# A change to a kernel

A Trainium2 kernel in raw Bass. Each change is traced through the code before it is run; then its result is given, and at the end why.

## The inputs

The reference program's inputs, by name, type and shape:

~~~text
x: float32 [32, 64, 512]
ctx_4096: float32 [32, 64, 512]
mask_1x1xSxS2_ff0: float32 [1, 1, 64, 64]
g_xattn: float32 [1]
g_ffn: float32 [1]
L0_xattn_Wq: float32 [4096, 512]
L0_xattn_Wk: float32 [1024, 512]
L0_xattn_Wv: float32 [1024, 512]
L0_xattn_Wo: float32 [512, 4096]
L0_xattn_q_norm_w: float32 [128]
L0_xattn_k_norm_w: float32 [128]
L0_ffn_gate_w: float32 [16, 512]
L0_ffn_w_gate_up: float32 [16, 256, 512]
L0_ffn_w_down: float32 [16, 512, 128]
L0_ffn_shared_w_gate_up: float32 [1024, 512]
L0_ffn_shared_w_down: float32 [512, 512]
~~~

## The kernel

This version passes the check below. Parts that the changes do not touch are left out, as marked.

~~~python
from contextlib import ExitStack
import numpy as np
import concourse.bass as bass
from concourse import mybir
F32 = mybir.dt.float32
F32R = mybir.dt.float32r
BF16 = mybir.dt.bfloat16
I32 = mybir.dt.int32
U32 = mybir.dt.uint32
ALU = mybir.AluOpType
ACT = mybir.ActivationFunctionType
AX = mybir.AxisListType.X
P = 128
B, S, D = 32, 64, 512
T = B * S
KD = D // P
H, KVH, HD = 32, 8, 128
HG = H // KVH
NT = T // P
CT = 2 * P
NC = T // CT
CB = CT // S
STEPS = KVH * NC
E, EI = 16, 128
SI = 512
NB = (2 * T + E * (P - 1)) // P + 1
NBX = NB + 2
EPS = 1e-5
KV_PIECES = ((0, 1024), (1024, 2048), (2048, 4096), (4096, 6144), (6144, 8192))
def build(nc, x, ctxT, wk, wv, w_att, w_shd, mask, g_x, g_f, q_w, k_w, gate, w_gu, w_dn, out):
    kbuf = nc.dram_tensor("kbuf", [STEPS, P, CT], F32, kind="Internal").ap()
    vbuf = nc.dram_tensor("vbuf", [STEPS, P, CT], F32, kind="Internal").ap()
    h2buf = nc.dram_tensor("h2buf", [T, D], F32, kind="Internal").ap()
    ybuf = nc.dram_tensor("ybuf", [NB * P, D], F32, kind="Internal").ap()
    slotbuf = nc.dram_tensor("slotbuf", [NB * P, 1], I32, kind="Internal").ap()
# ... lines 36 to 39 left out
    with ExitStack() as ctx:
        def sb(name, shape, dt=F32, stack=ctx):
            return stack.enter_context(nc.sbuf_tensor(name, shape, dt))
        def sem(name):
            return ctx.enter_context(nc.semaphore(name))
# ... lines 45 to 60 left out
        acc = sb("acc", [P, NT, D])
        accf = acc[:].rearrange("p n d -> p (n d)")
        with ExitStack() as a:
            hT = sb("hT", [P, NC, 2, KD, CT], F32R, a)
        wgu = sb("wgu", [P, E, KD * 2 * EI])
        with ExitStack() as a:
            W = [[sb(f"w{p}{'hl'[q]}", [P, 4096], F32R, a) for q in range(2)] for p in range(2)]
# ... lines 68 to 137 left out
        nb3 = sb("nb3", [P, NT])
        graw = sb("graw", [P, KD * E])
        with ExitStack() as a:
            g_hl = sb("g_hl", [P, KD, P], F32R, a)
        with ExitStack() as a:
            xg = [sb(f"xg{q}", [P, D], F32, a) for q in range(2)]
# ... lines 144 to 151 left out
        PS = [ctx.enter_context(nc.psum_tensor(f"ps{q}", [P, 512], F32)) for q in range(8)]
        setup_in, ident_ok, pool_const, const_act, const_dve = (
            sem("setup_in"), sem("ident_ok"), sem("pool_const"), sem("const_act"), sem("const_dve"))
        ctx_in, x_in, k_stored, v_stored = sem("ctx_in"), sem("x_in"), sem("k_stored"), sem("v_stored")
        kvw_in = [sem(f"kvw_in{q}") for q in range(len(KV_PIECES))]
# ... lines 157 to 159 left out
        v_done, v_evac, kT_done, kT_evac = sem("v_done"), sem("v_evac"), sem("kT_done"), sem("kT_evac")
        ln_st, ln_mv, ln_var, ln_rt, h_done, hT_done, hT_hi, hT_lo = (
            sem("ln_st"), sem("ln_mv"), sem("ln_var"), sem("ln_rt"), sem("h_done"), sem("hT_done"),
            sem("hT_hi"), sem("hT_lo"))
        w0_in, w_hi, w_lo, acc_zero = sem("w0_in"), sem("w_hi"), sem("w_lo"), sem("acc_zero")
        wr_in, kt_in, vt_in = sem("wr_in"), sem("kt_in"), sem("vt_in")
        q_done, q_copy, q_sq, ss_done, q_var, q_rt = (
# ... lines 167 to 178 left out
        shd_in, shd_hi, shd_lo = sem("shd_in"), sem("shd_hi"), sem("shd_lo")
        g_in, g_hi_ok, g_lo_ok, lg_done, lg_evac, lgt_done = (
            sem("g_in"), sem("g_hi_ok"), sem("g_lo_ok"), sem("lg_done"), sem("lg_evac"), sem("lgt_done"))
        tri_ok, rank_out = sem("tri_ok"), sem("rank_out")
        rt_sub, rt_exp, rt_dve, rank_in, rank_done, slot_ok = (
# ... lines 184 to 200 left out
        def _(sp):
            for s in (v_stored, k_stored, *y_st, *h2_stored):
                sp.sem_inc(s, 16)
            sp.dma_start(craw[:], ctxT[0]).then_inc(ctx_in, 16)
            for z, (c0, c1) in enumerate(KV_PIECES):
                if z == 3:
                    sp.dma_start(xt[0][:], x[0]).then_inc(x_in, 16)
                src = (wk, wv)[c0 // 4096][:, c0 % 4096:c0 % 4096 + c1 - c0]
                sp.dma_start(accf[:, c0:c1], src).then_inc(kvw_in[z], 16)
            sp.dma_start(qkw[:, 0:1], q_w).then_inc(setup_in, 16)
            sp.dma_start(qkw[:, 1:2], k_w).then_inc(setup_in, 16)
            for j, g in enumerate((g_x, g_f)):
                sp.dma_start(gcol[:, j:j + 1], g.to_broadcast([P, 1])).then_inc(setup_in, 16)
            for j in range(2):
                sp.dma_start(maskb[j * S:(j + 1) * S, :], mask).then_inc(setup_in, 16)
            for n in range(NT):
                if n + 1 < NT:
                    if n >= 1:
                        sp.wait_ge(h_done, n)
                    sp.wait_ge(x_in, 16 * (n + 1))
                    sp.dma_start(xt[(n + 1) % 2][:], x[n + 1]).then_inc(x_in, 16)
                if n % 2 == 0:
                    c = n // 2 + 1
                    sp.wait_ge(ctx_hi, c)
                    sp.wait_ge(ctx_lo, c)
                    sp.dma_start(craw[:], ctxT[c % NC]).then_inc(ctx_in, 16)
                if n == 1:
                    sp.wait_ge(kvw_lo, 3)
                    sp.dma_start(accf[:, 0:4096].rearrange("p (s n) -> p s n", s=NC),
                                 w_att[0:NC].rearrange("s p n -> p s n")).then_inc(w0_in, 16)
                sp.wait_ge(v_evac, 2 * n + 4)
                sp.dma_start(v_st[n // 2, n % 2], vo[:].rearrange("p (g t) -> p g t", g=KVH)).then_inc(v_stored, 16)
                sp.wait_ge(kT_evac, 2 * n + 4)
                sp.dma_start(k_st[n // 2, n % 2], ko[:]).then_inc(k_stored, 16)
            sp.wait_ge(v_stored, 16 * NT + 16)
            sp.wait_ge(k_stored, 16 * NT + 16)
            sp.wait_ge(w_hi, 8)
            sp.wait_ge(w_lo, 8)
            sp.dma_start(kt[:].rearrange("p b t -> p (b t)"), kbuf[0]).then_inc(kt_in, 16)
            sp.dma_start(vt[:].rearrange("p b t -> p (b t)"), vbuf[0]).then_inc(vt_in, 16)
            sp.dma_start(graw[:], gate).then_inc(g_in, 16)
            def next_loads(i, x_tiles=None):
                sp.wait_ge(s_done, i + 1)
                sp.dma_start(kt[:].rearrange("p b t -> p (b t)"), kbuf[i + 1]).then_inc(kt_in, 16)
                sp.wait_ge(v_split, 2 * i + 2)
                sp.dma_start(vt[:].rearrange("p b t -> p (b t)"), vbuf[i + 1]).then_inc(vt_in, 16)
                if x_tiles is not None:
                    x_tiles()
                sp.wait_ge(w_hi, i + 8)
                sp.wait_ge(w_lo, i + 8)
                sp.dma_start(wraw[:], w_att[i + NC]).then_inc(wr_in, 16)
            with sp.Fori(0, STEPS - NC) as i:
                next_loads(i)
            next_loads(STEPS - NC)
            sp.dma_start(xt3[0][:], x[0]).then_inc(x3_in[0], 16)
            sp.dma_start(xt3[1][:], x[1]).then_inc(x3_in[1], 16)
            next_loads(STEPS - NC + 1)
            with sp.Fori(0, NC - 3) as t:
                def x_tiles():
                    for q in range(2):
                        sp.wait_ge(x1_done, 2 * t + 1 + q)
                        sp.dma_start(xt3[q][:], x[2 * t + 2 + q]).then_inc(x3_in[q], 16)
                next_loads(t + STEPS - NC + 2, x_tiles)
            sp.wait_ge(w_hi, STEPS + 7)
            sp.wait_ge(w_lo, STEPS + 7)
            sp.dma_start(wraw[:], w_att[STEPS - 1 + NC]).then_inc(wr_in, 16)
            sp.wait_ge(pT_done, STEPS)
            sp.dma_start(draw[:], w_shd).then_inc(shd_in, 16)
            sp.dma_start(slotbuf.rearrange("(p b) o -> p (b o)", p=P), zi[:]).then_inc(zero_st, 16)
            for n in range(2 * (NC - 2), NT):
                sp.wait_ge(x1_done, n - 1)
                sp.dma_start(xt3[n % 2][:], x[n]).then_inc(x3_in[n % 2], 16)
            for q in range(4):
                sp.wait_ge(h2_done, q + 1)
                sp.dma_start(h2_t[q], h2[q][:]).then_inc(h2_stored[q], 16)
            with sp.Fori(0, NT // 4 - 1) as m:
                for q in range(4):
                    sp.wait_ge(h2_act, 4 * m + q + 1)
# ... lines 279 to 284 left out
            def load_gate_up(c):
                sp.wait_ge(gu_done, 8 * c + 8)
                sp.dma_start(wgu[:, bass.ds(4 * c, 4), :],
                             w_gu[bass.ds(4 * c, 4)].rearrange("e p n -> p e n")).then_inc(wgu_in, 16)
            with sp.Fori(0, 3) as c:
                load_gate_up(c)
            sp.wait_ge(scat, 16 * 2 * NT)
            sp.dma_start(srow[:], slotbuf.rearrange("(b p) o -> b (p o)", p=P)).then_inc(srow_in, 16)
            load_gate_up(3)
            with sp.Fori(0, NB // 2) as bb:
                for q in range(2):
                    b = 2 * bb + q
                    sp.wait_ge(ye_ok, b + 3)
                    sp.dma_start(y_t[b], ye[q][:]).then_inc(y_st[q], 16)
            with sp.Fori(0, NT) as n:
                sp.wait_ge(add2, n + 1)
                sp.dma_start(out[n], acc[:, n, :]).then_inc(out_st, 16)
            sp.wait_ge(out_st, 16 * NT)
            sp.wait_ge(wdn_in, 16)
            sp.wait_ge(wgu_in, 64)
        @block.gpsimd
        def _(pool):
            pool.memset(mhalf[:], -0.5).then_inc(pool_const, 1)
            pool.memset(ident[:], 0.0).then_inc(ident_ok, 1)
            pool.wait_ge(ident_ok, 1)
            pool.affine_select(out=ident[:], in_=ident[:], compare_op=ALU.not_equal, fill=1.0, base=0,
                               pattern=[[-1, P]], channel_multiplier=1).then_inc(ident_ok, 1)
            pool.memset(zi[:], 0).then_inc(pool_const, 1)
            pool.memset(sidx[:], 0).then_inc(pool_const, 1)
            pool.memset(ones[:], 1.0).then_inc(pool_const, 1)
            pool.memset(onesb[:], 1.0).then_inc(pool_const, 1)
            pool.memset(tri[:], 1.0).then_inc(pool_const, 1)
            pool.wait_ge(pool_const, 6)
            pool.affine_select(out=tri[:], in_=tri[:], compare_op=ALU.is_gt, fill=0.0, base=0,
                               pattern=[[1, P]], channel_multiplier=-1).then_inc(pool_const, 1)
            pool.iota(iota_e[:], pattern=[[1, E]], base=0, channel_multiplier=0,
                      allow_small_or_imprecise_dtypes=True).then_inc(pool_const, 1)
            pool.iota(iota_b[:], pattern=[[1, NBX]], base=0, channel_multiplier=0,
                      allow_small_or_imprecise_dtypes=True).then_inc(pool_const, 1)
            pool.iota(tok[:], pattern=[[P, NT]], base=0, channel_multiplier=1).then_inc(pool_const, 1)
            pool.wait_ge(pool_const, 10)
            with pool.Fori(0, NT) as n:
                pool.wait_ge(ln_var, n + 1)
                pool.tensor_tensor(rs1[:], ve1[:], mhalf[:, 0:1], ALU.pow).then_inc(ln_rt, 1)
                pool.wait_ge(k_var, n + 1)
                pool.tensor_tensor(kr[:], kv_[:], mhalf[:, 0:KVH], ALU.pow).then_inc(k_rt, 1)
            pool.wait_ge(kvw_lo, len(KV_PIECES))
            pool.memset(accf[:, 4096:8192], 0.0).then_inc(acc_zero, 1)
            pool.wait_ge(w_hi, 8)
            pool.wait_ge(w_lo, 8)
            pool.wait_ge(v_stored, 16 * NT + 16)
            pool.wait_ge(k_stored, 16 * NT + 16)
            pool.memset(onec[:], 1.0).then_inc(acc_zero, 1)
            for t in (ah, al):
                pool.memset(t[:, 1].rearrange("p h b s -> p (h b s)").bitcast(F32), 0.0).then_inc(acc_zero, 1)
            pool.memset(accf[:, 0:4096], 0.0).then_inc(acc_zero, 1)
            def split_squares(j):
                flat = lambda t: t.rearrange("p b h s -> p (b h s)")
                part = [flat(sqb[:, z, 0]) for z in range(3)]
                pool.wait_ge(q_sq, 2 * j + 1)
                pool.wait_ge(sq_b1, 2 * j + 1)
                pool.tensor_tensor(flat(sq[:, 0]), flat(sq[:, 0]), part[0], ALU.subtract).then_inc(sq_pool, 1)
                pool.wait_ge(sq_pool, 3 * j + 1)
                pool.sem_inc(pool_mark, 1)
                pool.tensor_copy(part[1], flat(sq[:, 0])).then_inc(sq_pool, 1)
                pool.wait_ge(sq_pool, 3 * j + 2)
                pool.tensor_tensor(part[2], flat(sq[:, 0]), part[1], ALU.subtract).then_inc(sq_pool, 1)
            def inverse_root(j):
                pool.wait_ge(q_var, j + 1)
                pool.tensor_tensor(qr[:], qv[:], mhalf[:, 0:8], ALU.pow).then_inc(q_rt, 1)
            with pool.Fori(0, STEPS) as j:
                split_squares(j)
                inverse_root(j)
                pool.wait_ge(vt_in, 16 * j + 16)
                pool.wait_ge(pv_done, 2 * j + 2)
                pool.sem_inc(pool_mark, 1)
                pool.tensor_copy(vhl[0][:], vt[:]).then_inc(v_split, 1)
                pool.wait_ge(v_split, 2 * j + 1)
                pool.tensor_tensor(vhl[1][:], vt[:], vhl[0][:], ALU.subtract).then_inc(v_split, 1)
            for z in range(2):
                ts = slice(z * 8, z * 8 + 8)
                pool.wait_ge(var3, z + 1)
                pool.tensor_tensor(rs3[:, ts], ve3[:, ts], mhalf[:, 0:8], ALU.pow).then_inc(rt3, 1)
            pool.wait_ge(shd_hi, 1)
            pool.wait_ge(o_done, 2 * STEPS + 1)
            pool.tensor_tensor(W[1][0][:, 2048:4096], draw[:], W[1][0][:, 0:2048], ALU.subtract).then_inc(shd_lo, 1)
            pool.wait_ge(slot_ok, 1)
            pool.wait_ge(zero_st, 16)
            for s in range(2):
                for n in range(NT):
                    pool.indirect_dma_start(slotbuf, bass.IndirectOffsetOnAxis(sli[:, s, n:n + 1], 0),
                                            tok[:, n:n + 1], None).then_inc(scat, 16)
            pool.wait_ge(sidx_ok, 1)
            for q in range(4):
                pool.wait_ge(h2_stored[q], 16 * (NT // 4) + 16)
            with pool.Fori(0, NBX // 2) as m:
                for q in range(2):
                    b = 2 * m + q
                    pool.wait_ge(xgT_done, b + 1)
                    pool.tensor_copy(icur[q][:], sidx[:, bass.ds(b, 1)]).then_inc(ic_ok, 1)
                    pool.wait_ge(ic_ok, b + 1)
                    pool.sem_inc(pool_mark, 1)
                    pool.indirect_dma_start(xg[q][:], None, h2buf,
                                            bass.IndirectOffsetOnAxis(icur[q][:, 0:1], 0)).then_inc(xg_in[q], 16)
            pool.wait_ge(y_st[0], 16 * (NB // 2) + 16)
            pool.wait_ge(y_st[1], 16 * (NB // 2) + 16)
            for n in range(NT):
                if n >= 4:
                    pool.wait_ge(add2, n - 3)
                for s, (y, y_in) in enumerate(((y1, y1_in), (y2, y2_in))):
                    pool.indirect_dma_start(y[n % 4][:], None, ybuf,
                                            bass.IndirectOffsetOnAxis(sli[:, s, n:n + 1], 0)).then_inc(y_in[n % 4], 16)
        def pv_view(bp, b2):
            return PS[4 + b2][:, bp * 256:(bp + 1) * 256].rearrange("p (h s) -> p h s", s=S)
        def split_product(pe, dst, l_hi, l_lo, r_hi, r_lo, first, last):
            pe.matmul(dst, l_hi, r_lo, start=first, stop=False)
            pe.matmul(dst, l_lo, r_hi, start=False, stop=False)
            return pe.matmul(dst, l_hi, r_hi, start=False, stop=last)
        @block.tensor
        def _(pe):
# ... lines 405 to 408 left out
            def kv_half(j, cp, tt):
                for k in range(KD):
                    if j == 0 and k % 2 == 0:
                        pe.wait_ge(kvw_lo, k // 2 + 1)
                    w = slice((j % 2) * 2048 + k * 512, (j % 2) * 2048 + (k + 1) * 512)
                    ts = slice(tt * P, (tt + 1) * P)
                    mm = split_product(pe, PS[j][:], c_hi[cp][:, k, ts], c_lo[cp][:, k, ts],
                                       W[j // 2][0][:, w], W[j // 2][1][:, w], k == 0, k == KD - 1)
                return mm
            with pe.Fori(0, NC // 2) as m:
                for cp in range(2):
                    for tt in range(2):
# ... lines 421 to 444 left out
            def q_head(hp, h, chunk, w):
                for k in range(KD):
                    c0 = k * 512 + (2 * hp + h) * P
                    hc = [hT[:, bass.ds(chunk, 1), x_, k, :].rearrange("p a t -> p (a t)") for x_ in range(2)]
                    mm = split_product(pe, PS[hp][:, h * CT:(h + 1) * CT], w[0][:, c0:c0 + P],
                                       w[1][:, c0:c0 + P], hc[0], hc[1], k == 0, k == KD - 1)
                return mm
            def scores(j):
                pe.wait_ge(q_copy, 2 * j + 2)
                pe.wait_ge(kt_in, 16 * j + 16)
                for hp in range(2):
                    for b in range(CB):
                        for h in range(2):
                            mm = pe.matmul(PS[3][h * S:(h + 1) * S, (CB * hp + b) * S:(CB * hp + b + 1) * S],
                                           qs[:, hp, b, h], kt[:, b, :], start=True, stop=True)
                mm.then_inc(s_done, 1)
            def q_sums(j):
                pe.wait_ge(sq_pool, 3 * j + 3)
                pe.wait_ge(sq_b1, 2 * j + 2)
                pe.wait_ge(sq_b2, j + 1)
                pe.wait_ge(sq_b3, j + 1)
                for hp in range(2):
                    for b in range(CB):
                        for z in range(3):
                            mm = pe.matmul(PS[2][:, CB * hp + b:CB * hp + b + 1],
                                           sqb[:, z, hp, b].rearrange("p h s -> p (h s)"), onec[:],
                                           start=(z == 0), stop=(z == 2))
                mm.then_inc(ss_done, 1)
            def project_out(bp, w_o, heads):
                for h in heads:
                    c0 = 2048 + h * 512
                    lh, ll = (t[:, bp, h].rearrange("p b s -> p (b s)") for t in (ah, al))
                    mm = split_product(pe, PS[6 + bp][:], lh, ll, w_o[0][:, c0:c0 + 512],
                                       w_o[1][:, c0:c0 + 512], h == 0, h == HG - 1)
                if heads[-1] == HG - 1:
                    mm.then_inc(o_done, 1)
            def transpose_probs(i):
                for m in range(4):
                    if m % 2 == 0:
                        pe.wait_ge(p_ready, 2 * i + 1 + m // 2)
                    src = pb[:, CB * (m // 2) + 2 * (m % 2):CB * (m // 2) + 2 * (m % 2) + 2, :]
                    mm = pe.transpose(PS[2 + m % 2][:, m // 2 * P:(m // 2 + 1) * P], src.rearrange("p b s -> p (b s)"), ident[:])
                mm.then_inc(pT_done, 1)
# ... lines 488 to 501 left out
            def step(i, chunk_q, w_q, w_o, w_before, q_ready, o_ready):
                if q_ready is not None:
                    pe.wait_ge(w_lo, q_ready)
                pe.wait_ge(sq_b1, 2 * i + 1)
                q_head(0, 0, chunk_q, w_q)
# ... lines 507 to 516 left out
                project_out(1, w_before, (3,))
                pe.wait_ge(w_lo, o_ready)
                pe.wait_ge(a_hi, 4 * i + 6)
                pe.wait_ge(a_lo, 4 * i + 6)
                pe.wait_ge(acc_done, 2 * i + 2)
                project_out(0, w_o, (0, 1, 2, 3))
            pe.wait_ge(w_lo, 4)
            for hp in range(2):
                q_head(hp, 0, 0, W[0])
                q_head(hp, 1, 0, W[0]).then_inc(q_done, 1)
            scores(0)
            pe.wait_ge(acc_zero, 4)
            q_sums(0)
            def group(i0, p, last=False):
                step(i0, 1, W[p], W[p], W[1 - p], None, i0 + 8)
                with pe.Fori(0, NC - 2) as t:
                    step(i0 + 1 + t, t + 2, W[p], W[p], W[p], None, i0 + 8)
                if not last:
                    step(i0 + NC - 1, 0, W[1 - p], W[p], W[p], i0 + 12, i0 + 8)
            with pe.Fori(0, KVH // 2 - 1) as gg:
                for p in range(2):
                    group(2 * NC * gg + NC * p, p)
# ... lines 539 to 555 left out
            def transpose_h2(n):
                if n < 4:
                    pe.wait_ge(h2_done, n + 1)
                else:
                    pe.wait_ge(h2_act, n - 3)
                    pe.wait_ge(h2T_lo, n - 3)
                for k in range(KD):
                    mm = pe.transpose(PS[n % 4][:, k * P:(k + 1) * P], h2[n % 4][:, k * P:(k + 1) * P], ident[:])
                mm.then_inc(h2T_done, 1)
            for n in range(4):
                transpose_h2(n)
            for c in range(4):
# ... lines 568 to 574 left out
                for k in range(KD):
                    for x_ in (1, 0):
                        mm = pe.matmul(PS[4 + c][:], g_hl[:, k, :], hT[:, 2 * c:2 * c + 2, x_, k, :],
                                       start=(k == 0 and x_ == 1), stop=(k == KD - 1 and x_ == 0))
                mm.then_inc(lg_done, 1)
            def gate_up(c, it, halves=(0, 1)):
                if halves[0] == 0:
                    pe.wait_ge(act_f, 4 * c + it + 1)
                for u in halves:
                    for k in range(KD):
                        c0 = k * 2 * SI + u * SI + it * P
                        mm = split_product(pe, PS[2 * (it % 2) + u][:], W[0][0][:, c0:c0 + P],
                                           W[0][1][:, c0:c0 + P], hT[:, bass.ds(2 * c, 2), 0, k, :],
                                           hT[:, bass.ds(2 * c, 2), 1, k, :], k == 0, k == KD - 1)
                    mm.then_inc(gu_done, 1)
            def down(c, it):
                pe.wait_ge(act_lo, 4 * c + it + 1)
                for tl in range(4):
                    if it == 0:
                        pe.wait_ge(sh_done, 4 * c + tl + 1)
                    c0 = it * 512
                    mm = split_product(pe, PS[4 + tl][:], W[1][1][:, c0 + tl * P:c0 + (tl + 1) * P],
                                       W[1][1][:, 2048 + c0 + tl * P:2048 + c0 + (tl + 1) * P],
                                       W[1][0][:, c0:c0 + 512], W[1][0][:, 2048 + c0:2048 + c0 + 512],
                                       it == 0, it == 3)
                    if it == 3:
                        mm.then_inc(dn_done, 1)
            def shared(c):
                for it in range(3):
                    gate_up(c, it)
                down(c, 0)
                gate_up(c, 3)
                for it in range(1, 4):
                    down(c, it)
# ... lines 609 to 630 left out
            for it in range(4):
                down(0, it)
            with pe.Fori(1, 3) as c:
                shared(c)
            gate_up(3, 0)
# ... lines 636 to 640 left out
            def expert_T(b, q):
                pe.wait_ge(xg_in[q], 8 * (b - q) + 16)
                for k in range(KD):
                    mm = pe.transpose(PS[q][:, k * P:(k + 1) * P], xg[q][:, k * P:(k + 1) * P], ident[:])
                mm.then_inc(xgT_done, 1)
            def expert_gate_up(b, q, e, ks):
                for k in ks:
                    mm = pe.matmul(PS[2 + q][:, 0:2 * EI], xgT[q][:, k, :],
                                   wgu[:, bass.ds(e, 1), k * 2 * EI:(k + 1) * 2 * EI].rearrange("p a n -> p (a n)"),
                                   start=(k == 0), stop=(k == KD - 1))
                if ks[-1] == KD - 1:
                    mm.then_inc(eg_done, 1)
            def expert_of(b, early=False):
                e = pe.value_load(ebi[0:1, bass.ds(b, 1)], min_val=0, max_val=E - 1)
                if early:
                    loads = pe.value_load(ebw[0:1, bass.ds(b, 1)], min_val=48, max_val=64)
                    pe.wait_ge(wgu_in, loads)
                return e
            def expert_down(b, q):
                e = expert_of(b)
                pe.wait_ge(eT_evac, b + 1)
                pe.wait_ge(ye_ok, b + 1)
                pe.matmul(PS[5 + q][:], acteT[:], wdn[:, bass.ds(e, 1), :].rearrange("p a n -> p (a n)"),
                          start=True, stop=True).then_inc(ed_done, 1)
# ... lines 665 to 675 left out
            def expert_step(b, q, early=False):
                expert_T(b + 2, q)
                e = expert_of(b + 1, early)
                pe.wait_ge(xgT_evac, b + 2)
                expert_gate_up(b + 1, 1 - q, e, (0, 1))
                pe.wait_ge(e_act, b + 1)
                pe.transpose(PS[4][:, 0:P], acte[:], ident[:]).then_inc(eT_done, 1)
                expert_gate_up(b + 1, 1 - q, e, (2, 3))
                expert_down(b, q)
            for b in range(2):
                expert_step(b, b, early=True)
            pe.wait_ge(wgu_in, 64)
            with pe.Fori(1, NB // 2) as m:
                for q in range(2):
                    expert_step(2 * m + q, q)
# ... lines 691 to 696 left out
        def _(act):
# ... lines 698 to 700 left out
            act.wait_ge(ctx_in, 16)
            act.copy(c_hi[0][:], craw[:]).then_inc(ctx_hi, 1)
            for z, (c0, c1) in enumerate(KV_PIECES):
                act.wait_ge(kvw_in[z], 16)
                act.copy(W[c0 // 4096][0][:, c0 % 4096:c0 % 4096 + c1 - c0], accf[:, c0:c1]).then_inc(kvw_hi, 1)
            act.wait_ge(setup_in, 96)
            act.activation(tg[:], gcol[:], ACT.Tanh).then_inc(const_act, 1)
            act.wait_ge(const_dve, 1)
            def split_first(slices):
                for z in slices:
                    act.copy(W[0][0][:, z * 512:(z + 1) * 512], accf[:, z * 512:(z + 1) * 512]).then_inc(w_hi, 1)
            def kv_tile(c, n, cp, tt, n_last=False):
                if tt == 1:
                    act.wait_ge(ctx_in, 16 * c + 32)
                    act.copy(c_hi[1 - cp][:], craw[:]).then_inc(ctx_hi, 1)
                for j in range(2):
                    act.wait_ge(k_done, 2 * n + 1 + j)
                    act.activation(ksq[:, j].rearrange("p g d -> p (g d)"), PS[j][:],
                                   ACT.Square).then_inc(k_sq, 1)
                if n_last:
                    act.wait_ge(w0_in, 16)
                    act.wait_ge(k_done, 2 * NT)
                    split_first(range(0, 4))
                act.wait_ge(v_stored, 16 * n + 16)
                for j in range(2):
                    act.wait_ge(v_done, 2 * n + 1 + j)
                    act.copy(vo[:, j * 512:(j + 1) * 512], PS[2 + j][:]).then_inc(v_evac, 1)
                act.wait_ge(hT_done, n + 1)
                act.copy(hT[:, bass.ds(c, 1), 0, :, tt * P:(tt + 1) * P].rearrange("p a k t -> p (a k) t"),
                         PS[6][:].rearrange("p (k t) -> p k t", k=KD)).then_inc(hT_hi, 1)
                act.wait_ge(k_stored, 16 * n + 16)
                for j in range(2):
                    act.wait_ge(kT_done, 2 * n + 1 + j)
                    act.activation(ko[:, 4 * j:4 * j + 4, :].rearrange("p g t -> p (g t)"), PS[4 + j][:],
                                   ACT.Copy, scale=wqk[:, 0:1]).then_inc(kT_evac, 1)
            with act.Fori(0, NC // 2 - 1) as m:
                for cp in range(2):
                    for tt in range(2):
                        kv_tile(2 * m + cp, 4 * m + 2 * cp + tt, cp, tt)
            for n in range(NT - 4, NT):
                kv_tile(n // 2, n, n // 2 % 2, n % 2, n_last=(n == NT - 1))
            split_first(range(4, 8))
            act.wait_ge(v_stored, 16 * NT + 16)
            act.wait_ge(k_stored, 16 * NT + 16)
            act.wait_ge(w_lo, 8)
            act.wait_ge(g_in, 16)
            act.wait_ge(const_dve, 2)
            act.copy(g_hl[:, :, 0:E], graw[:].rearrange("p (k e) -> p k e", k=KD)).then_inc(g_hi_ok, 1)
            q_view = lambda hp: PS[hp][:].rearrange("p (h b s) -> p b h s", h=2, b=CB)
            def q_out(hp, j):
                act.wait_ge(q_done, 2 * j + 1 + hp)
                act.copy(qs[:, hp], q_view(hp)).then_inc(q_copy, 1)
            def squares(hp, j):
                act.wait_ge(ss_done, j + 1)
                act.activation(sq[:, hp], q_view(hp), ACT.Square).then_inc(q_sq, 1)
                act.activation(sqb[:, 0, hp], q_view(hp), ACT.Square).then_inc(sq_b1, 1)
            def squares_2(j):
                act.wait_ge(sq_r, j + 1)
                act.copy(sqb[:, 1, 1], sq[:, 1]).then_inc(sq_b2, 1)
            def exps(j):
                for hp in range(2):
                    act.wait_ge(s_sub, 2 * j + 1 + hp)
                    act.activation(pb[:, CB * hp:CB * hp + CB, :], pb[:, CB * hp:CB * hp + CB, :], ACT.Exp).then_inc(
                        s_exp, 1)
            for hp in range(2):
                q_out(hp, 0)
                squares(hp, 0)
            squares_2(0)
            exps(0)
            def probs_hi(i):
                act.wait_ge(pT_done, i + 1)
                for bp in range(2):
                    act.copy(pt[0][:, bp, :], PS[2 + bp][:, 0:HG * S]).then_inc(pT_hi, 1)
            def a_hi_tile(i, bp):
                if bp == 1:
                    act.wait_ge(o_done, 2 * i + 1)
                    act.wait_ge(a_lo, 4 * i + 6)
                for b2 in range(2):
                    act.wait_ge(pv_done, 2 * i + 3 + b2)
                    act.copy(ah[:, bp, :, b2, :], pv_view(bp, b2)).then_inc(a_hi, 1)
            def split_slice(i, w, sl):
                act.wait_ge(wr_in, 16 * i + 16)
                act.copy(w[0][:, bass.ds(sl * 512, 512)] if not isinstance(sl, int) else
                         w[0][:, sl * 512:(sl + 1) * 512], wraw[:]).then_inc(w_hi, 1)
            def act_step(i, w, sl):
                act.wait_ge(s_done, i + 1)
                q_out(0, i + 1)
                squares(0, i + 1)
                probs_hi(i)
                q_out(1, i + 1)
                squares(1, i + 1)
                a_hi_tile(i, 0)
                squares_2(i + 1)
                a_hi_tile(i, 1)
                split_slice(i, w, sl)
                exps(i + 1)
            with act.Fori(0, KVH // 2 - 1) as gg:
                for p in range(2):
                    i0 = 2 * NC * gg + NC * p
                    with act.Fori(0, NC) as t:
                        act_step(i0 + t, W[1 - p], t)
            for p in range(2):
                i0 = STEPS - 2 * NC + NC * p
                with act.Fori(0, NC - p) as t:
                    act_step(i0 + t, W[1 - p], t)
            probs_hi(STEPS - 1)
# ... lines 807 to 809 left out
            act.wait_ge(shd_in, 16)
            act.copy(W[1][0][:, 0:2048], draw[:]).then_inc(shd_hi, 1)
            for n in range(NT):
                act.wait_ge(h2T_done, n + 1)
                act.copy(hT[:, n // 2, 0, :, (n % 2) * P:(n % 2 + 1) * P],
                         PS[n % 4][:].rearrange("p (k t) -> p k t", k=KD)).then_inc(h2T_hi, 1)
                if n + 4 < NT:
# ... lines 817 to 821 left out
            for c in range(4):
                act.wait_ge(lg_done, c + 1)
                act.copy(lgT[:, c * 512:(c + 1) * 512], PS[4 + c][0:E, :]).then_inc(lg_evac, 1)
                act.copy(lgT2[:, c * 512:(c + 1) * 512], PS[4 + c][2 * E:3 * E, :]).then_inc(lg_evac, 1)
            def silu_split(c, first=False):
                for it in range(4):
                    act.wait_ge(gu_done, 8 * c + 2 * it + 1)
                    act.wait_ge(act_f, 4 * c + it + 2)
                    act.activation(sgt[0][:], PS[2 * (it % 2)][:], ACT.Silu).then_inc(sil, 1)
                    if first and it == 0:
                        act.wait_ge(rt_sub, 1)
                        act.activation(rb[:], ra[:], ACT.Exp).then_inc(rt_exp, 1)
                    act.wait_ge(act_f, 4 * c + it + 3)
                    act.copy(W[1][1][:, it * 512:(it + 1) * 512], aft[0][:]).then_inc(act_hi, 1)
            silu_split(0, first=True)
            with act.Fori(1, 4) as c:
                silu_split(c)
            def xT_out(b, q):
                act.wait_ge(xgT_done, b + 3)
                act.copy(xgT[q][:].rearrange("p k t -> p (k t)"), PS[q][:]).then_inc(xgT_evac, 1)
            def silu(b, q):
                act.wait_ge(eg_done, b + 1)
                act.activation(sge[:], PS[2 + q][:, 0:EI], ACT.Silu).then_inc(e_sil, 1)
# ... lines 845 to 847 left out
            silu(0, 0)
            with act.Fori(0, NB // 2) as m:
                for q in range(2):
                    b = 2 * m + q
# ... lines 852 to 856 left out
        def _(dve):
# ... lines 858 to 865 left out
            for z, (c0, c1) in enumerate(KV_PIECES):
                dve.wait_ge(kvw_hi, z + 1)
                cs = slice(c0 % 4096, c0 % 4096 + c1 - c0)
                dve.tensor_tensor(W[c0 // 4096][1][:, cs], accf[:, c0:c1], W[c0 // 4096][0][:, cs],
                                  ALU.subtract).then_inc(kvw_lo, 1)
            dve.wait_ge(setup_in, 96)
            dve.tensor_tensor(wqk[:], qkw[:, 0:1], qkw[:, 1:2], ALU.mult).then_inc(const_dve, 1)
            def rest_first(slices):
                for z in slices:
                    dve.wait_ge(w_hi, z + 1)
                    cs = slice(z * 512, (z + 1) * 512)
                    dve.tensor_tensor(W[0][1][:, cs], accf[:, cs], W[0][0][:, cs], ALU.subtract).then_inc(w_lo, 1)
            def kv_tile(c, n, cp, tt, n_last=False):
                dve.wait_ge(x_in, 16 * n + 16)
                dve.bn_stats(st1[:], xt[tt][:]).then_inc(ln_st, 1)
                dve.wait_ge(ln_st, n + 1)
                dve.sem_inc(dve_mark, 1)
                dve.bn_aggr(mv1[:], st1[:]).then_inc(ln_mv, 1)
                dve.wait_ge(ln_mv, n + 1)
                dve.tensor_scalar(ve1[:], mv1[:, 1:2], EPS, None, ALU.add).then_inc(ln_var, 1)
                if tt == 1:
                    dve.wait_ge(ctx_hi, c + 2)
                    dve.tensor_tensor(c_lo[1 - cp][:], craw[:], c_hi[1 - cp][:],
                                      ALU.subtract).then_inc(ctx_lo, 1)
                dve.wait_ge(ln_rt, n + 1)
                dve.tensor_scalar(h1[:], xt[tt][:], mv1[:, 0:1], rs1[:, 0:1], ALU.subtract,
                                  ALU.mult).then_inc(h_done, 1)
                dve.wait_ge(k_sq, 2 * n + 2)
                dve.tensor_reduce(kss[:], ksq[:].rearrange("p j g d -> p (j g) d"), AX,
                                  ALU.add).then_inc(k_ss, 1)
                dve.wait_ge(k_ss, n + 1)
                dve.tensor_scalar(kv_[:], kss[:], 1.0 / HD, EPS, ALU.mult, ALU.add).then_inc(k_var, 1)
                dve.wait_ge(k_rt, n + 1)
                for j in range(2):
                    dve.tensor_tensor(kn[:, 4 * j:4 * j + 4, :],
                                      PS[j][:].rearrange("p (g d) -> p g d", d=HD),
                                      kr[:, 4 * j:4 * j + 4].unsqueeze(2).to_broadcast([P, 4, HD]),
                                      ALU.mult).then_inc(kn_done, 1)
                if n_last:
                    rest_first(range(0, 4))
                dve.wait_ge(hT_hi, n + 1)
                ts = slice(tt * P, (tt + 1) * P)
                dve.tensor_tensor(hT[:, bass.ds(c, 1), 1, :, ts].rearrange("p a k t -> p (a k) t"),
                                  PS[6][:].rearrange("p (k t) -> p k t", k=KD),
                                  hT[:, bass.ds(c, 1), 0, :, ts].rearrange("p a k t -> p (a k) t"),
                                  ALU.subtract).then_inc(hT_lo, 1)
            with dve.Fori(0, NC // 2 - 1) as m:
                for cp in range(2):
                    for tt in range(2):
                        kv_tile(2 * m + cp, 4 * m + 2 * cp + tt, cp, tt)
            for n in range(NT - 4, NT):
                kv_tile(n // 2, n, n // 2 % 2, n % 2, n_last=(n == NT - 1))
            rest_first(range(4, 8))
            def squares_rest(j):
                dve.wait_ge(sq_b1, 2 * j + 2)
                dve.wait_ge(q_sq, 2 * j + 2)
                dve.tensor_tensor(sq[:, 1], sq[:, 1], sqb[:, 0, 1], ALU.subtract).then_inc(sq_r, 1)
            def squares_last(j):
                dve.wait_ge(sq_r, j + 1)
                dve.wait_ge(sq_b2, j + 1)
                dve.tensor_tensor(sqb[:, 2, 1], sq[:, 1], sqb[:, 1, 1], ALU.subtract).then_inc(sq_b3, 1)
            def add_out(count, bp, tile):
                dve.wait_ge(o_done, count)
                dst = accf[:, bass.ds(tile * D, D)] if not isinstance(tile, int) else \
                    accf[:, tile * D:(tile + 1) * D]
                dve.tensor_tensor(dst, PS[6 + bp][:], dst, ALU.add).then_inc(acc_done, 1)
            def a_rest(i, bp):
                for b2 in range(2):
                    dve.wait_ge(a_hi, 4 * i + 5 + 2 * bp + b2)
                    dve.tensor_tensor(al[:, bp, :, b2, :], pv_view(bp, b2), ah[:, bp, :, b2, :],
                                      ALU.subtract).then_inc(a_lo, 1)
            def softmax(j, *meanwhile):
                per_row = lambda t: t[:].unsqueeze(2).to_broadcast([P, 8, S])
                dve.wait_ge(ss_done, j + 2)
                dve.tensor_scalar(qv[:], PS[2][:, 0:8], HD * EPS, None, ALU.add).then_inc(q_var, 1)
                half = lambda t, hp: t[:, CB * hp:CB * hp + CB, :]
                half_row = lambda t, hp: t[:, CB * hp:CB * hp + CB].unsqueeze(2).to_broadcast([P, CB, S])
                if meanwhile:
                    meanwhile[0]()
                dve.wait_ge(q_rt, j + 1)
                dve.wait_ge(s_done, j + 1)
                dve.tensor_tensor(pb[:], PS[3][:].rearrange("p (b s) -> p b s", s=S), per_row(qr),
                                  ALU.mult).then_inc(s_scaled, 1)
                dve.wait_ge(s_scaled, j + 1)
                dve.tensor_tensor(pb[:], pb[:], maskb[:].unsqueeze(1).to_broadcast([P, 8, S]),
                                  ALU.add).then_inc(s_masked, 1)
                dve.wait_ge(s_masked, j + 1)
                dve.tensor_reduce(mx[:], pb[:], AX, ALU.max).then_inc(s_max, 1)
                dve.wait_ge(s_max, j + 1)
                for hp in range(2):
                    dve.tensor_tensor(half(pb, hp), half(pb, hp), half_row(mx, hp), ALU.subtract).then_inc(s_sub, 1)
                if meanwhile:
                    meanwhile[1]()
                dve.wait_ge(s_exp, 2 * j + 2)
                dve.tensor_reduce(sm[:], pb[:], AX, ALU.add).then_inc(s_sum, 1)
                dve.wait_ge(s_sum, j + 1)
                dve.reciprocal(rc[:], sm[:]).then_inc(s_rcp, 1)
                dve.wait_ge(s_rcp, j + 1)
                for hp in range(2):
                    dve.tensor_tensor(half(pb, hp), half(pb, hp), half_row(rc, hp), ALU.mult).then_inc(p_ready, 1)
            def probs_lo(i):
                for bp in range(2):
                    dve.wait_ge(pT_hi, 2 * i + 1 + bp)
                    dve.tensor_tensor(pt[1][:, bp, :], PS[2 + bp][:, 0:HG * S], pt[0][:, bp, :],
                                      ALU.subtract).then_inc(pT_evac, 1)
            def slice_lo(i, w, sl):
                dve.wait_ge(w_hi, i + 9)
                ws = bass.ds(sl * 512, 512) if not isinstance(sl, int) else slice(sl * 512, (sl + 1) * 512)
                dve.tensor_tensor(w[1][:, ws], wraw[:], w[0][:, ws], ALU.subtract).then_inc(w_lo, 1)
            def residual(n, b):
                row = acc[:, n, :] if isinstance(n, int) else acc[:, bass.ds(n, 1), :].rearrange("p a d -> p (a d)")
                st = st3[:, n, :] if isinstance(n, int) else st3[:, bass.ds(n, 1), :].rearrange("p a d -> p (a d)")
                dve.wait_ge(x3_in[b], 8 * (n - b) + 16)
                dve.scalar_tensor_tensor(out=row, in0=row, scalar=tg[:, 0:1], in1=xt3[b][:],
                                         op0=ALU.mult, op1=ALU.add).then_inc(x1_done, 1)
                dve.wait_ge(x1_done, n + 1)
                dve.bn_stats(st, row).then_inc(st_done, 1)
            def dve_step(i, w, sl, tile, tile_before, complete=(None, None)):
                probs_lo(i)
                if complete[0] is not None:
                    residual(complete[0], 1)
                squares_rest(i + 1)
                a_rest(i, 0)
                squares_last(i + 1)
                if complete[1] is not None:
                    residual(complete[1], 0)
                def while_root():
                    add_out(2 * i + 1, 1, tile_before)
                    a_rest(i, 1)
                softmax(i + 1, while_root, lambda: add_out(2 * i + 2, 0, tile))
                slice_lo(i, w, sl)
            dve.wait_ge(v_stored, 16 * NT + 16)
            dve.wait_ge(k_stored, 16 * NT + 16)
            dve.wait_ge(pool_const, 10)
            dve.tensor_copy(trib[:], tri[:]).then_inc(tri_ok, 1)
            dve.memset(g_hl[:].rearrange("p k e -> p (k e)").bitcast(F32), 0.0).then_inc(const_dve, 1)
            dve.wait_ge(g_hi_ok, 1)
            dve.wait_ge(const_dve, 2)
            dve.tensor_tensor(g_hl[:, :, 2 * E:3 * E], graw[:].rearrange("p (k e) -> p k e", k=KD), g_hl[:, :, 0:E],
                              ALU.subtract).then_inc(g_lo_ok, 1)
            dve.wait_ge(acc_zero, 5)
            squares_rest(0)
            squares_last(0)
            softmax(0)
            def group(i0, p):
                dve_step(i0, W[1 - p], 0, 0, NT - 1)
                with dve.Fori(0, NC - 2) as t:
                    dve_step(i0 + 1 + t, W[1 - p], t + 1, 2 * t + 2, 2 * t + 1)
                dve_step(i0 + NC - 1, W[1 - p], NC - 1, NT - 2, NT - 3)
            with dve.Fori(0, KVH // 2 - 1) as gg:
                for p in range(2):
                    group(2 * NC * gg + NC * p, p)
            group(STEPS - 2 * NC, 0)
            i0 = STEPS - NC
            dve_step(i0, W[0], 0, 0, NT - 1)
            dve.wait_ge(const_act, 1)
            dve_step(i0 + 1, W[0], 1, 2, 1, (None, 0))
            with dve.Fori(0, NC - 3) as t:
                dve_step(i0 + 2 + t, W[0], t + 2, 2 * t + 4, 2 * t + 3, (2 * t + 1, 2 * t + 2))
            def statistics(z):
                for n in range(8 * z, 8 * z + 8):
                    dve.wait_ge(st_done, n + 1)
                    dve.bn_aggr(mv3[:, n, :], st3[:, n, :]).then_inc(mv_done, 1)
                dve.wait_ge(mv_done, 8 * z + 8)
                dve.tensor_scalar(ve3[:, 8 * z:8 * z + 8], mv3[:, 8 * z:8 * z + 8, 1], EPS, None,
                                  ALU.add).then_inc(var3, 1)
            def normalise(n):
                dve.wait_ge(rt3, n // 8 + 1)
                dve.tensor_scalar(h2[n % 4][:], acc[:, n, :], mv3[:, n, 0:1], rs3[:, n:n + 1], ALU.subtract,
                                  ALU.mult).then_inc(h2_done, 1)
            def shift(z):
                ts = slice(8 * z, 8 * z + 8)
                dve.wait_ge(rt3, z + 1)
                dve.scalar_tensor_tensor(out=nb3[:, ts], in0=mv3[:, ts, 0], scalar=-1.0, in1=rs3[:, ts],
                                         op0=ALU.mult, op1=ALU.mult).then_inc(nb_ok, 1)
            def h2T_rest(n):
                dve.wait_ge(h2T_hi, n + 1)
                part = [hT[:, n // 2, x_, :, (n % 2) * P:(n % 2 + 1) * P] for x_ in range(2)]
                dve.tensor_tensor(part[1], PS[n % 4][:].rearrange("p (k t) -> p k t", k=KD), part[0],
                                  ALU.subtract).then_inc(h2T_lo, 1)
# ... lines 1046 to 1072 left out
            def shared_in(c, it):
                dve.wait_ge(sil, 4 * c + it + 1)
                dve.wait_ge(gu_done, 8 * c + 2 * it + 2)
                if not (isinstance(c, int) and c == 0 and it == 0):
                    dve.wait_ge(act_lo, 4 * c + it)
                dve.tensor_tensor(aft[0][:], PS[2 * (it % 2) + 1][:], sgt[0][:], ALU.mult).then_inc(act_f, 1)
                dve.wait_ge(act_f, 4 * c + it + 3)
                dve.wait_ge(act_hi, 4 * c + it + 1)
                dve.tensor_tensor(W[1][1][:, 2048 + it * 512:2048 + (it + 1) * 512], aft[0][:],
                                  W[1][1][:, it * 512:(it + 1) * 512], ALU.subtract).then_inc(act_lo, 1)
            def shared_out(c):
                for tl in range(4):
                    dve.wait_ge(dn_done, 4 * c + tl + 1)
                    n = 4 * c + tl
                    dst = accf[:, n * D:(n + 1) * D] if isinstance(n, int) else accf[:, bass.ds(n * D, D)]
                    dve.scalar_tensor_tensor(out=dst, in0=PS[4 + tl][:], scalar=tg[:, 1:2], in1=dst,
                                             op0=ALU.mult, op1=ALU.add).then_inc(sh_done, 1)
            def shared(c):
                for it in range(4):
                    shared_in(c, it)
                shared_out(c)
            links = [0]
            def link(ins):
                links[0] += 1
                ins.then_inc(rt_dve, 1)
                dve.wait_ge(rt_dve, links[0])
            over_e = lambda t: t.unsqueeze(2).to_broadcast([P, NT, E])
            over_n = lambda t: t.unsqueeze(1).to_broadcast([P, NT, E])
            dve.wait_ge(lgt_done, 1)
            logits, logits2 = (PS[4][:, z * NT * E:(z + 1) * NT * E].rearrange("p (n e) -> p n e", e=E)
# ... lines 1103 to 1120 left out
            link(dve.tensor_tensor(cw[:, 1, :], m8[:, :, 1], rsr[:], ALU.mult))
            link(dve.tensor_scalar(cw[:], cw[:], tg[:, 1:2], None, ALU.mult))
            dve.wait_ge(st_done, 2 * NT)
            for s, oh in enumerate((oh1, oh2)):
# ... lines 1125 to 1129 left out
            dve.tensor_copy(ra[:].rearrange("p n e -> p (n e)"), PS[5][:, 0:NT * E]).then_inc(rank_out, 1)
            dve.tensor_scalar(stb[:], PS[6][:, 0:E], 1.0 / P, None, ALU.mult).then_inc(rank_out, 1)
            shared_in(0, 2)
            dve.wait_ge(rank_out, 2)
# ... lines 1134 to 1136 left out
            link(dve.tensor_tensor(stb[:], endb[:], nbk[:], ALU.subtract))
            link(dve.tensor_scalar(stb[:], stb[:], float(P), None, ALU.mult))
            link(dve.tensor_tensor(ra[:], ra[:], over_n(stb[:]), ALU.add))
            shared_in(0, 3)
# ... lines 1141 to 1146 left out
            link(dve.tensor_reduce(ebf[:], ebt, AX, ALU.add))
            link(dve.tensor_scalar(ebf[:], ebf[:], float(E - 1), None, ALU.min))
            link(dve.tensor_copy(ebi[:], ebf[:]))
            link(dve.tensor_scalar(ebf[:], ebf[:], float(3 * E // 4), 16.0, ALU.is_ge, ALU.mult))
            link(dve.tensor_scalar(ebf[:], ebf[:], 48.0, None, ALU.add))
            link(dve.tensor_copy(ebw[:], ebf[:]))
            dve.tensor_copy(sli[:], slf[:]).then_inc(slot_ok, 1)
            shared_out(0)
            with dve.Fori(1, 3) as c:
                shared(c)
            dve.wait_ge(srow_in, 16)
# ... lines 1158 to 1163 left out
            def gated(b, q):
                dve.wait_ge(e_sil, b + 1)
                dve.tensor_tensor(acte[:], PS[2 + q][:, EI:2 * EI], sge[:], ALU.mult).then_inc(e_act, 1)
            gated(0, 0)
            with dve.Fori(0, NB // 2) as m:
                for q in range(2):
                    b = 2 * m + q
# ... lines 1171 to 1191 left out
            dve.wait_ge(sh_done, 20)
            with dve.Fori(1, NT // 4) as m:
                combine(m)
def kernel(**inputs):
# ... lines 1196 to 1200 left out
    def by_k(w):
        return w.reshape(w.shape[0], KD, P).transpose(2, 1, 0)
    def halves(w):
        return pt(by_k(w).reshape(P, KD, 2, 512).transpose(0, 2, 1, 3).reshape(P, 4096))
# ... lines 1205 to 1226 left out
    aps = {k: nc.dram_tensor(f"in_{k}", v.shape, mybir.dt.from_np(v.dtype), kind="ExternalInput").ap()
           for k, v in arrays.items()}
    out = nc.dram_tensor("out_0", (NT, P, D), F32, kind="ExternalOutput").ap()
# ... lines 1230 to 1233 left out
~~~

## The check

Each version is built for the chip and then run in the instruction-level simulator with its race detector on. The run must end, and the outputs must be finite and agree with the reference within bounds. A version can fail by a data race, a semaphore race, a deadlock, NaN or inf, wrong values, a read of memory that it has not written, or a refusal by the build. The simulator fills memory that was never written with NaN and refuses most reads of bytes that still belong to an earlier tile. The race detector takes semaphore waits and drains, with what follows from them, as order. Queue order serves between TensorE's matmuls and transposes, except in the row-tile case below; on another engine it does not order a compute instruction's write after an earlier compute instruction's read, whatever the distance. It also counts as data races, when nothing orders them, two engines on one PSUM bank and 32-partition quadrant, reads included; two matmuls from different row tiles of one tiling mode into one bank and quadrant; and two Pool instructions in which different Q7 cores both read or both write the same 16 partitions, the cores being counted from each operand's start partition. A wait on an engine's compute instruction covers its earlier compute instructions. Most reads of SBUF or PSUM bytes last written under another tensor's name are refused, padding included.

## Change 1, to the kernel above

~~~diff
--- before.py
+++ after.py
@@ -234,8 +234,7 @@
                 sp.dma_start(k_st[n // 2, n % 2], ko[:]).then_inc(k_stored, 16)
             sp.wait_ge(v_stored, 16 * NT + 16)
             sp.wait_ge(k_stored, 16 * NT + 16)
-            sp.wait_ge(w_hi, 8)
-            sp.wait_ge(w_lo, 8)
+            sp.wait_ge(hT_lo, NT)
             sp.dma_start(kt[:].rearrange("p b t -> p (b t)"), kbuf[0]).then_inc(kt_in, 16)
             sp.dma_start(vt[:].rearrange("p b t -> p (b t)"), vbuf[0]).then_inc(vt_in, 16)
             sp.dma_start(graw[:], gate).then_inc(g_in, 16)
@@ -330,14 +329,12 @@
                 pool.tensor_tensor(kr[:], kv_[:], mhalf[:, 0:KVH], ALU.pow).then_inc(k_rt, 1)
             pool.wait_ge(kvw_lo, len(KV_PIECES))
             pool.memset(accf[:, 4096:8192], 0.0).then_inc(acc_zero, 1)
-            pool.wait_ge(w_hi, 8)
-            pool.wait_ge(w_lo, 8)
+            pool.wait_ge(hT_lo, NT)
             pool.wait_ge(v_stored, 16 * NT + 16)
             pool.wait_ge(k_stored, 16 * NT + 16)
             pool.memset(onec[:], 1.0).then_inc(acc_zero, 1)
             for t in (ah, al):
                 pool.memset(t[:, 1].rearrange("p h b s -> p (h b s)").bitcast(F32), 0.0).then_inc(acc_zero, 1)
-            pool.memset(accf[:, 0:4096], 0.0).then_inc(acc_zero, 1)
             def split_squares(j):
                 flat = lambda t: t.rearrange("p b h s -> p (b h s)")
                 part = [flat(sqb[:, z, 0]) for z in range(3)]
@@ -352,15 +349,23 @@
             def inverse_root(j):
                 pool.wait_ge(q_var, j + 1)
                 pool.tensor_tensor(qr[:], qv[:], mhalf[:, 0:8], ALU.pow).then_inc(q_rt, 1)
-            with pool.Fori(0, STEPS) as j:
-                split_squares(j)
-                inverse_root(j)
+            def split_v(j):
                 pool.wait_ge(vt_in, 16 * j + 16)
                 pool.wait_ge(pv_done, 2 * j + 2)
                 pool.sem_inc(pool_mark, 1)
                 pool.tensor_copy(vhl[0][:], vt[:]).then_inc(v_split, 1)
                 pool.wait_ge(v_split, 2 * j + 1)
                 pool.tensor_tensor(vhl[1][:], vt[:], vhl[0][:], ALU.subtract).then_inc(v_split, 1)
+            split_squares(0)
+            inverse_root(0)
+            split_v(0)
+            pool.wait_ge(w_hi, 8)
+            pool.wait_ge(w_lo, 8)
+            pool.memset(accf[:, 0:4096], 0.0).then_inc(acc_zero, 1)
+            with pool.Fori(1, STEPS) as j:
+                split_squares(j)
+                inverse_root(j)
+                split_v(j)
             for z in range(2):
                 ts = slice(z * 8, z * 8 + 8)
                 pool.wait_ge(var3, z + 1)
@@ -739,13 +744,9 @@
                         kv_tile(2 * m + cp, 4 * m + 2 * cp + tt, cp, tt)
             for n in range(NT - 4, NT):
                 kv_tile(n // 2, n, n // 2 % 2, n % 2, n_last=(n == NT - 1))
-            split_first(range(4, 8))
             act.wait_ge(v_stored, 16 * NT + 16)
             act.wait_ge(k_stored, 16 * NT + 16)
-            act.wait_ge(w_lo, 8)
-            act.wait_ge(g_in, 16)
-            act.wait_ge(const_dve, 2)
-            act.copy(g_hl[:, :, 0:E], graw[:].rearrange("p (k e) -> p k e", k=KD)).then_inc(g_hi_ok, 1)
+            act.wait_ge(hT_lo, NT)
             q_view = lambda hp: PS[hp][:].rearrange("p (h b s) -> p b h s", h=2, b=CB)
             def q_out(hp, j):
                 act.wait_ge(q_done, 2 * j + 1 + hp)
@@ -766,7 +767,11 @@
                 q_out(hp, 0)
                 squares(hp, 0)
             squares_2(0)
+            split_first(range(4, 8))
             exps(0)
+            act.wait_ge(g_in, 16)
+            act.wait_ge(const_dve, 2)
+            act.copy(g_hl[:, :, 0:E], graw[:].rearrange("p (k e) -> p k e", k=KD)).then_inc(g_hi_ok, 1)
             def probs_hi(i):
                 act.wait_ge(pT_done, i + 1)
                 for bp in range(2):
@@ -996,6 +1001,9 @@
                 slice_lo(i, w, sl)
             dve.wait_ge(v_stored, 16 * NT + 16)
             dve.wait_ge(k_stored, 16 * NT + 16)
+            squares_rest(0)
+            squares_last(0)
+            softmax(0, lambda: rest_first(range(4, 8)), lambda: None)
             dve.wait_ge(pool_const, 10)
             dve.tensor_copy(trib[:], tri[:]).then_inc(tri_ok, 1)
             dve.memset(g_hl[:].rearrange("p k e -> p (k e)").bitcast(F32), 0.0).then_inc(const_dve, 1)
@@ -1004,9 +1012,6 @@
             dve.tensor_tensor(g_hl[:, :, 2 * E:3 * E], graw[:].rearrange("p (k e) -> p k e", k=KD), g_hl[:, :, 0:E],
                               ALU.subtract).then_inc(g_lo_ok, 1)
             dve.wait_ge(acc_zero, 5)
-            squares_rest(0)
-            squares_last(0)
-            softmax(0)
             def group(i0, p):
                 dve_step(i0, W[1 - p], 0, 0, NT - 1)
                 with dve.Fori(0, NC - 2) as t:
~~~

### Trace

1. The diff, hunk by hunk.
   - SP: the waits `w_hi, 8` and `w_lo, 8` before the first `kt`, `vt` and `graw` loads become `sp.wait_ge(hT_lo, NT)`.
   - Pool, first part: the same swap before the memsets of `onec`, `ah` and `al`. The low memset `accf[:, 0:4096]` leaves this place.
   - Pool loop: trip 0 is peeled and the `vt` part becomes `split_v`. After trip 0 come the waits `w_hi 8` and `w_lo 8`, then the low memset. The loop is now `Fori(1, STEPS)`.
   - ACT: `split_first(range(4, 8))` moves behind `squares_2(0)`. The `g_hl` copy with its waits moves behind `exps(0)`. The wait `w_lo 8` becomes `hT_lo NT`.
   - DVE: `squares_rest(0)`, `squares_last(0)` and `softmax(0, ...)` move ahead of the `pool_const`, `g_hl` and `acc_zero` waits. `rest_first(range(4, 8))` now also runs inside `softmax` as the first `meanwhile`, while `q_rt` is outstanding.

2. Does `rest_first(range(4, 8))` run twice on DVE? The context after the kv tiles still prints `rest_first(rest...)`, that is `rest_first(range(4, 8))`, directly after the `for n in range(NT - 4, NT)` loop, and no DVE hunk removes that line. The two DVE hunks start at lines 996 and 1004; the old call stands near line 915. The line offset confirms this: the ACT hunks give 739→744, 766→767 and then 771; the next hunk is at 996→1001, an offset of +5. Before it, the SP hunk gives -1, the Pool hunks -3 in total and then +5, and ACT adds -3 and then +4, which gives +1 at its end. These are worked out next.

3. Offsets by hunk lengths: `-234,8 +234,7` is -1. `-330,14 +329,12` is -2, total -3. `-352,15 +349,23` is +8, total +5. `-739,13 +744,9` is -4, total +1. `-766,7 +767,11` is +4, total +5. The next header is `-996,6 +1001,9`, offset +5. So no line was removed between ACT and line 996, and the old `rest_first(range(4, 8))` stays in DVE's stream before `dve.wait_ge(v_stored, ...)`. Steps 1 and 2 agree: the call exists twice.

4. What does the retained call wait for? Its first trip is z=4: `dve.wait_ge(w_hi, z + 1)`, so `w_hi` ≥ 5. `w_hi` increments come from ACT: `split_first(range(0, 4))` in tile 15 gives 4, and `split_first(range(4, 8))` gives 5 to 8. The other source is `split_slice`, which runs later on the same ACT stream.

5. When does ACT reach 5 now? Its order is: `hT_lo, NT`; `q_out(0,0)`; `squares(0,0)`; `q_out(1,0)`; `squares(1,0)`; `squares_2(0)`; `split_first(range(4, 8))`. `squares_2(0)` opens with `act.wait_ge(sq_r, 1)`. The printed producer of `sq_r` is DVE's `squares_rest`: `dve.tensor_tensor(sq[:, 1], ...).then_inc(sq_r, 1)`. DVE's first `squares_rest(0)` stands after the waits `v_stored` and `k_stored`, which come after the retained `rest_first(range(4, 8))`.

6. Is there a cycle? DVE at z=4 waits for `w_hi` 5; ACT gives 5 only after `sq_r` 1; DVE gives `sq_r` 1 only after passing z=4. An early `sq_r` increment in the left-out lines 858-865 would be needed to break this. The printed waits leave no room for one: `squares_last(j)` waits `sq_r, j + 1` right after `squares_rest(j)`, whose increment makes it j+1 when the start is 0, and that wait is what orders its read of `sq[:, 1]` behind the write. An initial bump would make that wait empty. So `sq_r` starts at 0 and the cycle holds on every schedule.

7. Do the other engines get there? ACT's `hT_lo, NT` is met: DVE increments it once per tile, sixteen times, the last before the retained call. `squares` waits `ss_done, 1`; `softmax` waits `ss_done, j + 2`, which fits a start value of 1. `q_done` 1 and 2 come from PE after `w_lo, 4`, which DVE gives in tile 15. So ACT reaches `squares_2(0)` and stops there. PE stops in `q_sums(0)`, which needs `sq_b2` 1 and `sq_b3` 1. Pool stops in `inverse_root(0)` for lack of `q_var` 1. SP stops in `next_loads(0)`, at the latest at `v_split, 2`.

8. Remaining places, briefly, as if the cycle were absent. `acc_zero` counts stay in order: high memset 1, `onec` 2, `ah` 3, `al` 4, low memset 5. PE's `acc_zero, 4` still covers `onec` and the zeros, and DVE's `acc_zero, 5` still precedes every `add_out`.

9. Are the early buffers safe behind `hT_lo, NT`? DVE's final kv instruction is the last `hT_lo`; the wait covers its earlier ones. ACT's last kv instructions, the `ko` copies, are covered by `k_stored, 16 * NT + 16`, and the `vo` copies by `v_stored`. The `wraw` load keeps its own `w_hi, i + 8` and `w_lo, i + 8`. PE's `q_head` reads columns up to 1536 + 384 + 128 = 2048, below the part split late, and `project_out(0, ...)` waits `w_lo` 8.

10. A second effect of the duplicate: a second `rest_first` would raise `w_lo` to 12 and make later counts such as `i + 8` pass early. It is never reached.

11. Weighing: the certain fault is the DVE-ACT cycle `w_hi` 5 → `sq_r` 1 → DVE. It is met before any later miscount and holds on all schedules, with no memory access at fault before it. Its one dependence is that the retained line was not cut by the diff, which the hunk offsets show. The forecast is a deadlock right after the kv phase.

Verdict before the run: it deadlocks (chance of passing: 3 in 100).

### Result

The version deadlocked.

~~~text
DeadlockException: Deadlock detected!
simulate(): machine quiescent with 17 timeline(s) still parked — deadlock:
  core 0 I-1262: parked on SemWait { wait: SyncWait { sync_type: semaphore, id: 161, ant_name: Some("sq_b2"), wait_mode: sem_ge_imm, wait_value: Some(1), wait_reg: None }, receive_overhead_ns: 12 }
  core 0 I-231: parked on SemWait { wait: SyncWait { sync_type: semaphore, id: 163, ant_name: Some("v_split"), wait_mode: sem_ge_reg, wait_value: None, wait_reg: Some("SP_tmp_228") }, receive_overhead_ns: 0 }
  core 0 I-4860: parked on SemWait { wait: SyncWait { sync_type: semaphore, id: 160, ant_name: Some("sq_r"), wait_mode: sem_ge_imm, wait_value: Some(1), wait_reg: None }, receive_overhead_ns: 8 }
  core 0 I-516: parked on SemWait { wait: SyncWait { sync_type: semaphore, id: 147, ant_name: Some("q_var"), wait_mode: sem_ge_imm, wait_value: Some(1), wait_reg: None }, receive_overhead_ns: 35 }
[cut]
~~~

## Trying a fix

Step 6 of the trace found this fault: sq_r 1 (I-4860) is ACT in squares_2(0). The parks on sq_b2 1 (PE), q_var 1 (Pool) and v_split (SP) are those of step 7. DVE's w_hi line is in the cut part. The duplicate early rest_first call must go.

~~~diff
--- before.py
+++ after.py
@@ -921,5 +921,4 @@
             for n in range(NT - 4, NT):
                 kv_tile(n // 2, n, n // 2 % 2, n % 2, n_last=(n == NT - 1))
-            rest_first(range(4, 8))
             def squares_rest(j):
                 dve.wait_ge(sq_b1, 2 * j + 2)
~~~

DVE now reaches squares_rest(0) without w_hi 5, so ACT passes sq_r 1 and raises w_hi to 8 before the call inside softmax needs it. That call alone takes w_lo from 4 to 8, the count expected by i + 8. The low memset follows both counts, and q_var orders its increment after PE's acc_zero 4. The remaining risk is a left-out buffer placement under the earlier loads and writes behind hT_lo. Chance of passing: 86 in 100.

The patched version passed the check.

The run confirms the deadlock is gone and reports no fault; the patched version was not run on a chip. The patch cures the fault and gives up no part of the change: the call inside `softmax(0, ...)` stays. The forecast's "raises w_hi to 8 before the call inside softmax needs it" is not guaranteed: each trip waits `w_hi, z + 1`, so DVE may still wait there for ACT. The try guessed at no left-out line in its cause.

## Why change 1 failed

The rule comes from the code: on in-order streams, two waits that cross, each standing ahead of every increment that could meet the other, are never met. Before the change the retained DVE call was safe, because ACT ran `split_first(range(4, 8))` right after its kv tiles with no `sq_r` wait in front. A chip would hang too (not run): the Trainium skill's page "Debugging Trainium Hangs" lists unsatisfiable semaphore waits as a cause.

The trace in hindsight. The forecast was right, by the right cause. Steps 5 and 6 decided it, and they hold.

Step 2 has a false sum: "ACT adds -3 and then +4, which gives +1 at its end". The ACT hunks are `-739,13 +744,9` and `-766,7 +767,11`, so they give -4 and +4, and the offset ends at +5, as step 3 recounts. The step also quotes `rest_first(rest...)`, which the code does not contain; the line reads `rest_first(range(4, 8))`. The conclusion that the old call stays holds.

Step 6 inferred the start value of `sq_r` from the printed waits, with DVE's lines 858-865 left out; the park on value 1 settles that doubt. Step 7's stops for ACT, PE, Pool and SP match the four printed parks.

Step 10's second fault, `w_lo` reaching 12, is absent from the patched version: one call remains, so the count there is 8.

To carry over. When a change adds a call at a new place in an engine's stream, check in the diff, hunk offsets included, whether the old call is gone, then follow each wait of a surviving old call to its producer and see whether that producer now waits on something later in the same stream.
